# A change to a kernel

A Trainium2 kernel in raw Bass. Each change is traced through the code before it is run; then its result is given, and at the end why.

## The inputs

From the reference program:

~~~python
kernel_name = 'mk_prb_d1_jaxref_r4_d9dd17'
~~~

The reference program's inputs, by name, type and shape:

~~~text
L0_attn_x: float32 [8, 1024, 256]
L0_attn_Wq: float32 [256, 256]
L0_attn_Wk: float32 [128, 256]
L0_attn_Wv: float32 [128, 256]
L0_attn_Wo: float32 [256, 256]
L0_attn_bo: float32 [256]
L0_ffn_weight_q: int8 [256, 256]
L0_ffn_weight_scale: float32 [256]
L0_ffn_bias: float32 [256]
~~~

## The kernel

This version passes the check below. Parts that the changes do not touch are left out, as marked.

~~~python
from contextlib import ExitStack
import numpy as np
import concourse.bass as bass
import concourse.mybir as mybir
from concourse.alu_op_type import AluOpType as ALU
F32 = mybir.dt.float32
BF16 = mybir.dt.bfloat16
I8 = mybir.dt.int8
I32 = mybir.dt.int32
ACT = mybir.ActivationFunctionType
AX_X = mybir.AxisListType.X
P = 128
BATCH, SEQ, EMBED = 8, 1024, 256
HEADS, KV_HEADS, HEAD_DIM = 16, 8, 16
GROUP = HEADS // KV_HEADS
TOKENS = BATCH * SEQ
TILES = TOKENS // P
UNITS = BATCH * KV_HEADS
BLOCKS = SEQ // P
HALF = SEQ // 2
EC = EMBED // P
PARTS = 3
QK_CHUNKS = 3
PAIRS = ((3, 0, 0, 0, 1), (2, 1, 0, 0, 1), (1, 2, 0, 0, 0))
SPLIT_ROWS = sum(p[0] for p in PAIRS) * HEAD_DIM
ALIBI_ROWS = 3 * BLOCKS
ROW_K = SPLIT_ROWS + ALIBI_ROWS
MAX_ROWS = 2
COL_K = ROW_K + MAX_ROWS
# ... lines 30 to 32 left out
Q_MAX = 127.0
# ... lines 34 to 39 stand in the diff
PBUFS = 4
SLOTS = 2 * BLOCKS
ROW_SET = 3 + 1 + GROUP * 3 + 1
COL_SET = ROW_SET + GROUP * MAX_ROWS
def alibi_rows():
    tok = np.arange(SEQ)
    block, inside = tok // P, tok % P
# ... lines 47 to 53 stand in the diff
    dist = -abs(np.arange(P)[:, None] - np.arange(P)[None, :]).astype(np.float64)
# ... lines 55 to 57 left out
def build(nc, x, wqk_t, wv_t, wo_t, w8_t, w_scale, bias_attn, bias_lin, q_alibi, k_alibi, diag,
          eye, parts_dram, out):
    ctx = ExitStack()
    with ctx:
        def sb(name, shape, dt=F32):
            return ctx.enter_context(nc.sbuf_tensor(name, shape, dt))
        def sem(name):
            return ctx.enter_context(nc.semaphore(name))
        wqk = sb("wqk", [P, EC, QK_CHUNKS * P])
        wv = sb("wv", [P, EC, P])
        wo = sb("wo", [P, EC, EMBED])
        w8_words = sb("w8_words", [P, EC, EMBED // 4], I32)
        w8 = sb("w8", [P, EC, EMBED], BF16)
        wscale = sb("wscale", [P, EMBED])
        bias = sb("bias", [P, EMBED])
        bias2 = sb("bias2", [P, EMBED])
        eye_f = sb("eye_f", [P, P])
        eye_b = sb("eye_b", [P, P], BF16)
        half_pow = sb("half_pow", [P, 1])
        base = sb("base", [P, RING, EMBED])
# ... lines 78 to 80 left out
        xn = sb("xn", [P, 2, EMBED])
# ... lines 82 to 95 stand in the diff
        d_row = sb("d_row", [P, 2, GROUP * P], BF16)
        k_col = sb("k_col", [P, 2, SEQ], BF16)
        q_col = sb("q_col", [P, 2, GROUP, SEQ], BF16)
# ... lines 99 to 101 left out
        neg_max = sb("neg_max", [P, 2, MAX_ROWS * BLOCKS], BF16)
        neg_max_t = sb("neg_max_t", [MAX_ROWS * BLOCKS, 2, P], BF16)
        probs = sb("probs", [P, PBUFS, GROUP, SEQ])
# ... lines 105 to 121 stand in the diff
        xn_ready = sem("xn_ready")
        xscale_ready = sem("xscale_ready")
        xq_ready = sem("xq_ready")
        xn_turned = sem("xn_turned")
        xn_t_ready = sem("xn_t_ready")
        qkv_made = sem("qkv_made")
# ... lines 128 to 134 stand in the diff
        lin_made = sem("lin_made")
        lin_scaled = sem("lin_scaled")
        base_ready = sem("base_ready")
# ... lines 138 to 140 left out
        row_scores = sem("row_scores")
# ... lines 142 to 144 left out
        max_t_ready = sem("max_t_ready")
# ... lines 146 to 151 left out
        att_normed = sem("att_normed")
        att_tile_ready = sem("att_tile_ready")
        att_turned = sem("att_turned")
        att_t_ready = sem("att_t_ready")
# ... lines 156 to 162 stand in the diff
            eng.wait_ge(s, value)
        def wait_apart(eng, s, value):
            if isinstance(value, int) and value <= 0:
                return
            if not isinstance(value, int):
                eng.wait_ge(consts_loaded, CONSTS)
            eng.wait_ge(s, value)
# ... lines 170 to 178 left out
        def run_units(eng, unit):
            for first, end, prep, prev, proj, row_heads, row_set in SEGMENTS:
                flags = dict(prep=prep, prev=prev, proj=proj, row_heads=row_heads, row_set=row_set)
                if end - first == 1:
                    unit(first, first % 2, flags)
                else:
                    assert (end - first) % 2 == 0
# ... lines 186 to 202 stand in the diff
        @block.sync
        def _(sp):
            def load_x(t):
                sp.dma_start(base[:, bass.ds(t % RING, 1), :].rearrange("p a d -> p (a d)"),
# ... lines 207 to 213 stand in the diff
            def load_set(u, k_dst, q_dst, d_dst, k_rows, done):
                g, tok = u % KV_HEADS, (u // KV_HEADS) * SEQ
# ... lines 216 to 239 left out
            def place_max(u, par, e):
                wait_apart(sp, max_t_ready, GROUP * u + e + 1)
                for m in range(MAX_ROWS):
                    sp.dma_start(q_col[ROW_K + m:ROW_K + m + 1, par, e, :].rearrange(
# ... lines 244 to 306 stand in the diff
        def _(pool):
# ... lines 308 to 310 left out
            pool.wait_ge(consts_loaded, CONSTS)
# ... lines 312 to 314 left out
            def find_rstd(t, par):
                wait_apart(pool, stats_ready, 2 * (t + 1))
                wait_apart(pool, xn_ready, t - 1)
                pool.tensor_scalar(rstd[:, par, 0:1], mean_var[:, par, 1:2], LN_EPS, 1.0, ALU.add,
                                   ALU.mult).then_inc(rstd_ready, 1)
# ... lines 320 to 392 stand in the diff
                dve.bn_aggr(mean_var[:, par, :], stats[:, par, :]).then_inc(stats_ready, 1)
            def normalise(t, par):
                dve.wait_ge(stats_ready, 2 * t + 2)
                dve.wait_ge(rstd_ready, 2 * (t + 1))
                wait(dve, xq_ready, 3 * (t - 1))
                wait(dve, xn_turned, t - 1)
                dve.tensor_scalar(xn[:, par, :], x_at(t), mean_var[:, par, 0:1], rstd[:, par, 1:2],
                                  ALU.subtract, ALU.mult).then_inc(xn_ready, 1)
            def find_scale(t, par):
                dve.wait_ge(xn_ready, t + 1)
                wait(dve, lin_scaled, t - 1)
                dve.tensor_reduce(amax[:, par, :], xn[:, par, :], AX_X, ALU.max,
                                  apply_absolute_value=True).then_inc(xscale_ready, 1)
                dve.wait_ge(xscale_ready, 3 * t + 1)
                dve.tensor_scalar(xscale[:, par, :], amax[:, par, :], Q_EPS, 1.0 / Q_MAX, ALU.max,
# ... lines 408 to 424 stand in the diff
                    wait(dve, max_split, 2 * (n - 1))
                dve.tensor_reduce(row_max[:, e, qb:qb + 1], ps_row[qb % 2][:, :], AX_X,
                                  ALU.max).then_inc(row_max_found, 1)
            def split_max(n, e):
                dve.wait_ge(row_max_found, BLOCKS * (n + 1))
                wait(dve, max_turned, n - 1)
                dve.tensor_scalar(neg_max[:, e, 0:BLOCKS], row_max[:, e, :], -1.0, None,
                                  ALU.mult).then_inc(max_split, 1)
                dve.wait_ge(max_split, 2 * n + 1)
                dve.scalar_tensor_tensor(out=neg_max[:, e, BLOCKS:2 * BLOCKS], in0=row_max[:, e, :],
# ... lines 435 to 443 stand in the diff
                turned = ps_work[:, :].rearrange("p (s e h c) -> p e h s c", s=4, e=GROUP, h=2)
                dve.reciprocal(rsum[:, :, :],
                               ps_work[:, :].rearrange("p (s j c) -> p s j c", s=4, j=4)[
                                   :, :, :, HEAD_DIM:HEAD_DIM + 1].rearrange(
                                       "p s j c -> p s (j c)")).then_inc(rsum_ready, 1)
                dve.wait_ge(rsum_ready, u + 1)
                for e in range(GROUP):
                    dst = att[:, bass.ds(u // KV_HEADS % 2 * BLOCKS, BLOCKS),
                              bass.ds(u % KV_HEADS * GROUP * HEAD_DIM + e * HEAD_DIM, HEAD_DIM)]
                    sums = rsum[:, :, 2 * e:2 * e + 2].rearrange("p s h -> p h s").unsqueeze(3)
                    dve.tensor_tensor(dst.rearrange("p (h s) c -> p h s c", h=2),
# ... lines 455 to 466 stand in the diff
                for s in range(SLOTS):
                    if s < BLOCKS and f["row_heads"] >= 1:
                        reduce_block(GROUP * u + 3, 1, s)
# ... lines 470 to 533 stand in the diff
                    wait(act, pv_done, BLOCKS * u + c - PBUFS + 1)
                for h in range(2):
                    act.wait_ge(col_scores, 2 * SLOTS * u + 2 * s + h + 1)
                    act.activation(probs[:, c % PBUFS, e, h * HALF:(h + 1) * HALF], ps_col[h][:, :],
                                   ACT.Exp, scale=SCALE).then_inc(exp_done, 1)
            def keep_pv(u):
# ... lines 540 to 549 stand in the diff
                for s in range(SLOTS):
# ... lines 551 to 615 stand in the diff
                q = q_row[0:ROW_K, par, e, qb * P:(qb + 1) * P]
                for h in range(2):
                    here = ps_row[qb % 2][:, h * HALF:(h + 1) * HALF]
                    mm = pe.matmul(here, q, k_row[0:ROW_K, par, h * HALF:(h + 1) * HALF], start=True,
                                   stop=(h != diag_half))
                    if h == diag_half:
                        mm = pe.matmul(here[:, diag_at:diag_at + P], eye_b[:, :],
                                       d_row[:, par, e * P:(e + 1) * P], start=False, stop=True)
# ... lines 624 to 643 stand in the diff
                k = k_col[0:COL_K, par, c * P:(c + 1) * P]
                for h in range(2):
                    wait(pe, exp_done, 2 * SLOTS * u + 2 * s + h - 1)
# ... lines 647 to 652 left out
            def pv_block(u, par, c):
# ... lines 654 to 661 left out
                mm.then_inc(pv_done, 1)
            def turn_pv(u):
                pe.wait_ge(pv_copied, u + 1)
                for s in range(4):
# ... lines 666 to 685 stand in the diff
                    col_block(u, par, s)
                    if s < BLOCKS and f["row_heads"] >= 1:
                        row_block(GROUP * u + 3, 1 - par, 1, s)
                    if s >= BLOCKS and f["row_heads"] >= 2:
                        if s == BLOCKS:
                            wait_row_set(u + 2, par)
                        row_block(GROUP * u + 4, par, 0, s - BLOCKS)
                    if s == 1 and f["prev"]:
# ... lines 694 to 750 stand in the diff
# ... lines 751 to 771 left out
    parts_dram = nc.dram_tensor("parts_dram", (QK_CHUNKS * P, PARTS, TOKENS), BF16).ap()
# ... lines 773 to 776 left out
~~~

## The check

Each version is built for the chip and then run in the instruction-level simulator with its race detector on. The run must end, and the outputs must be finite and agree with the reference within bounds. A version can fail by a data race, a semaphore race, a deadlock, NaN or inf, wrong values, a read of memory that it has not written, or a refusal by the build. The simulator fills memory that was never written with NaN and refuses most reads of bytes that still belong to an earlier tile.

## Change 1, to the kernel above

~~~diff
--- before.py
+++ after.py
@@ -34,6 +34,8 @@
 ROUND = 12582912.0
 SCALE = HEAD_DIM ** -0.5
 PREP_AHEAD = 11
+FIRST_TILES = 9
+BULK_TILES = 8
 OUT_BEHIND = 9
 RING = 32
 ATT_RING = 16
@@ -47,7 +49,7 @@
     onehot = (block[None, :] == np.arange(BLOCKS)[:, None]).astype(np.float64)
     far = np.arange(BLOCKS)[:, None] - block[None, :]
     q = np.stack([2.0 ** -(1 + e) * np.concatenate([onehot, onehot, onehot * inside])
-                  for e in range(GROUP)])
+                  for e in range(GROUP)], 1)
     one = np.concatenate([-float(P) * abs(far), np.sign(far) * inside[None, :], -np.sign(far) * 1.0])
     k = np.stack([np.concatenate([4.0 ** -g * one, np.ones((MAX_ROWS, SEQ))])
                   for g in range(KV_HEADS)])
@@ -82,14 +84,14 @@
         amax = sb("amax", [P, 2, 1])
         xscale = sb("xscale", [P, 2, 1])
         xinv = sb("xinv", [P, 2, 1])
+        xclip = sb("xclip", [P, EMBED])
         xround = sb("xround", [P, EMBED])
-        xint = sb("xint", [P, EMBED])
         xq = sb("xq", [P, 2, EMBED], BF16)
         xn_t = sb("xn_t", [P, EC, P])
         xq_t = sb("xq_t", [P, EC, P], BF16)
-        rest = sb("rest", [P, QK_CHUNKS * P])
+        rest = sb("rest", [P, 2, QK_CHUNKS * P])
         parts = sb("parts", [P, 2, PARTS, QK_CHUNKS * P], BF16)
-        lin = sb("lin", [P, EMBED])
+        lin = sb("lin", [P, 2, EMBED])
         v_all = sb("v_all", [P, RING, P])
         k_row = sb("k_row", [P, 2, SEQ], BF16)
         q_row = sb("q_row", [P, 2, GROUP, SEQ], BF16)
@@ -105,17 +107,20 @@
         pv_out = sb("pv_out", [P, HALF])
         rsum = sb("rsum", [P, 4, 4])
         att = sb("att", [P, ATT_RING, EMBED])
-        att_tile = sb("att_tile", [P, EMBED])
-        att_t = sb("att_t", [P, EC, P])
+        att_tile = sb("att_tile", [P, 2, EMBED])
+        att_t = sb("att_t", [P, 2, EC, P])
         out_tile = sb("out_tile", [P, 2, EMBED])
         ps_row = [ctx.enter_context(nc.psum_tensor(f"ps_row{i}", [P, SEQ], F32)) for i in range(2)]
         ps_col = [ctx.enter_context(nc.psum_tensor(f"ps_col{i}", [P, HALF], F32)) for i in range(2)]
         ps_pv = ctx.enter_context(nc.psum_tensor("ps_pv", [P, HALF], F32))
         ps_work = ctx.enter_context(nc.psum_tensor("ps_work", [P, HALF], F32))
-        work_b = ps_work[:, :].bitcast(BF16)
+        early = [(ps_row[i][:, 0:HALF], ps_row[i][:, HALF:SEQ]) for i in range(2)]
+        work = (ps_work[:, :], ps_work[:, :])
         consts_loaded = sem("consts_loaded")
+        alibi_loaded = sem("alibi_loaded")
         consts_made = sem("consts_made")
         w8_ready = sem("w8_ready")
+        first_x_loaded = [sem(f"first_x_loaded{i}") for i in range(2)]
         x_loaded = sem("x_loaded")
         stats_ready = sem("stats_ready")
         rstd_ready = sem("rstd_ready")
@@ -128,7 +133,8 @@
         v_kept = sem("v_kept")
         high_ready = sem("high_ready")
         rest_ready = sem("rest_ready")
-        parts_ready = sem("parts_ready")
+        middle_ready = sem("middle_ready")
+        low_ready = sem("low_ready")
         parts_stored = sem("parts_stored")
         xq_turned = sem("xq_turned")
         xq_t_ready = sem("xq_t_ready")
@@ -156,7 +162,8 @@
         projected = sem("projected")
         out_ready = sem("out_ready")
         out_stored = [sem(f"out_stored{i}") for i in range(2)]
-        CONSTS = 16 * 16
+        CONSTS = 16 * 8
+        ALIBI = 16 * 2
         def wait(eng, s, value):
             if isinstance(value, int) and value <= 0:
                 return
@@ -186,17 +193,14 @@
                     with eng.Fori(first, end - 1, 2) as u0:
                         for j in range(2):
                             unit(u0 + j, (first + j) % 2, flags)
-        def prepare_first(eng, prepare):
-            prepare(0, 0)
-            with eng.Fori(1, PREP_AHEAD - 1, 2) as t0:
+        def staggered(eng, first, end, step):
+            step(first, None, first % 2)
+            step(first + 1, first, (first + 1) % 2)
+            with eng.Fori(first + 2, end - 2, 2) as t0:
                 for j in range(2):
-                    prepare(t0 + j, (1 + j) % 2)
-        def project_last(eng, project):
-            first = UNITS - OUT_BEHIND
-            with eng.Fori(first, TILES - 1, 2) as t0:
-                for j in range(2):
-                    project(t0 + j, (first + j) % 2)
-            project(TILES - 1, (TILES - 1) % 2)
+                    step(t0 + j, t0 + j - 1, (first + j) % 2)
+            step(end - 1, end - 2, (end - 1) % 2)
+            step(None, end - 1, end % 2)
         def bank_half(block):
             return block // (BLOCKS // 2), (block % (BLOCKS // 2)) * P
         block = ctx.enter_context(nc.Block())
@@ -207,7 +211,7 @@
                              x[bass.ds(t * P, P), :]).then_inc(x_loaded, 16)
             def store_parts(t, par):
                 wait_apart(sp, parts_stored, 16 * QK_CHUNKS * t)
-                wait_apart(sp, parts_ready, 2 * (t + 1))
+                wait_apart(sp, low_ready, t + 1)
                 for c in range(QK_CHUNKS):
                     sp.dma_start(parts_dram[c * P:(c + 1) * P, :, bass.ds(t * P, P)],
                                  parts[:, par, :, c * P:(c + 1) * P]).then_inc(parts_stored, 16)
@@ -244,63 +248,74 @@
                         "p (a r) -> p a r", a=BLOCKS),
                         neg_max_t[m * BLOCKS:(m + 1) * BLOCKS, e, :]).then_inc(
                             col_set_loaded[par], 16)
-            for dst, src in ((wqk, wqk_t), (wv, wv_t), (wo, wo_t), (w8_words, w8_t)):
+            sp.dma_start(base[:, 0, :], x[0:P, :]).then_inc(first_x_loaded[0], 16)
+            sp.dma_start(eye_f[:, :], eye).then_inc(consts_loaded, 16)
+            sp.dma_start(base[:, 1:BULK_TILES, :],
+                         x[P:BULK_TILES * P, :].rearrange("(t p) d -> p t d", p=P)).then_inc(
+                             first_x_loaded[1], 16)
+            for dst, src in ((wqk, wqk_t), (wv, wv_t), (w8_words, w8_t), (wo, wo_t)):
                 sp.dma_start(dst[:, :, :], src.rearrange("(c p) n -> p c n", p=P)).then_inc(
                     consts_loaded, 16)
             for dst, src in ((wscale, w_scale), (bias, bias_attn), (bias2, bias_lin)):
                 sp.dma_start(dst[:, :], src.unsqueeze(0).broadcast_to([P, EMBED])).then_inc(
                     consts_loaded, 16)
-            sp.dma_start(eye_f[:, :], eye).then_inc(consts_loaded, 16)
-            for s in range(2):
-                for e in range(GROUP):
-                    for dst in (q_row, q_col):
-                        sp.dma_start(dst[SPLIT_ROWS:ROW_K, s, e, :], q_alibi[e]).then_inc(
-                            consts_loaded, 16)
-            load_x(0)
-            def prepare(t, par):
-                wait_apart(sp, x_loaded, 16 * (t + 1))
-                load_x(t + 1)
-                store_parts(t, par)
-            prepare_first(sp, prepare)
-            wait_apart(sp, parts_stored, 16 * QK_CHUNKS * PREP_AHEAD)
+            load_x(BULK_TILES)
+            for dst in (q_row, q_col):
+                sp.dma_start(dst[SPLIT_ROWS:ROW_K, :, :, :].rearrange("r s e n -> r s (e n)"),
+                             q_alibi.rearrange("r e n -> r (e n)").unsqueeze(1).broadcast_to(
+                                 [ALIBI_ROWS, 2, GROUP * SEQ])).then_inc(alibi_loaded, 16)
+            def next_x(t):
+                wait_apart(sp, x_loaded, 16 * (t - BULK_TILES))
+                load_x(t)
+            store_parts(0, 0)
+            with sp.Fori(1, BULK_TILES - 2, 2) as t0:
+                for j in range(2):
+                    store_parts(t0 + j, (1 + j) % 2)
+            store_parts(BULK_TILES - 1, (BULK_TILES - 1) % 2)
+            sp.wait_ge(parts_stored, 16 * QK_CHUNKS * BULK_TILES)
             load_row_set(0, 0)
+            next_x(9)
+            store_parts(8, 0)
             load_row_set(1, 1)
             load_col_set(0, 0)
+            next_x(10)
+            store_parts(9, 1)
             place_max(0, 0, 0)
+            store_parts(10, 0)
             place_max(0, 0, 1)
-            wait_apart(sp, row_scores, GROUP * BLOCKS)
+            sp.wait_ge(row_scores, GROUP * BLOCKS)
             load_row_set(2, 0)
             def unit(u, par, f):
                 if f["prep"]:
                     if f["proj"]:
                         wait_apart(sp, out_ready, u - OUT_BEHIND)
-                    wait_apart(sp, x_loaded, 16 * (u + PREP_AHEAD))
-                    if not (isinstance(u, int) and u == 0):
-                        load_x(u + PREP_AHEAD)
+                    next_x(u + PREP_AHEAD)
                 not_last = not (isinstance(u, int) and u == UNITS - 1)
                 if not_last:
                     wait_apart(sp, col_scores, 2 * SLOTS * u)
                     load_col_set(u + 1, 1 - par)
                     place_max(u + 1, 1 - par, 0)
-                if f["prep"]:
-                    store_parts(u + PREP_AHEAD, (par + PREP_AHEAD) % 2)
+                if f["proj"]:
+                    store_out(u - OUT_BEHIND, (par + OUT_BEHIND) % 2)
                 if not_last:
                     place_max(u + 1, 1 - par, 1)
                 if f["row_set"]:
                     wait_apart(sp, row_scores, BLOCKS * GROUP * (u + 2))
-                    if f["prep"]:
-                        wait_apart(sp, parts_stored, 16 * QK_CHUNKS * (u + PREP_AHEAD))
-                    else:
-                        wait_apart(sp, parts_stored, 16 * QK_CHUNKS * TILES)
+                    wait_apart(sp, parts_stored,
+                               16 * QK_CHUNKS * (u + PREP_AHEAD if f["prep"] else TILES))
                     load_row_set(u + 3, 1 - par)
-                if f["proj"]:
-                    store_out(u - OUT_BEHIND, (par + OUT_BEHIND) % 2)
+                if f["prep"]:
+                    store_parts(u + PREP_AHEAD, (par + PREP_AHEAD) % 2)
             def store_out(t, par):
                 wait_apart(sp, out_ready, t + 1)
                 sp.dma_start(out[bass.ds(t * P, P), :], out_tile[:, par, :]).then_inc(
                     out_stored[par], 16)
             run_units(sp, unit)
-            project_last(sp, store_out)
+            first = TILES - OUT_BEHIND
+            with sp.Fori(first, TILES - 2, 2) as t0:
+                for j in range(2):
+                    store_out(t0 + j, (first + j) % 2)
+            store_out(TILES - 1, (TILES - 1) % 2)
             for s in out_stored:
                 wait_apart(sp, s, 16 * TILES // 2)
         @block.gpsimd
@@ -320,73 +335,64 @@
                 wait_apart(pool, rstd_ready, 2 * t + 1)
                 pool.tensor_tensor(rstd[:, par, 1:2], rstd[:, par, 0:1], half_pow[:, :],
                                    ALU.pow).then_inc(rstd_ready, 1)
-            def quantise(t, par):
-                wait_apart(pool, xscale_ready, 3 * (t + 1))
-                wait_apart(pool, xq_ready, 3 * t)
-                pool.tensor_scalar(xround[:, :], xn[:, par, :], xinv[:, par, :], ROUND, ALU.mult,
-                                   ALU.add).then_inc(xq_ready, 1)
-                wait_apart(pool, xq_ready, 3 * t + 1)
-                pool.tensor_scalar(xint[:, :], xround[:, :], -ROUND, 1.0, ALU.add,
-                                   ALU.mult).then_inc(xq_ready, 1)
-                wait_apart(pool, xq_ready, 3 * t + 2)
-                wait_apart(pool, xq_turned, t - 1)
-                pool.tensor_scalar(xq[:, par, :], xint[:, :], Q_MAX, -Q_MAX - 1, ALU.min,
-                                   ALU.max).then_inc(xq_ready, 1)
-            def split_rest(t, par):
-                wait_apart(pool, rest_ready, t + 1)
-                wait_apart(pool, parts_stored, 16 * QK_CHUNKS * (t - 1))
-                pool.tensor_copy(parts[:, par, 1, :], rest[:, :]).then_inc(parts_ready, 1)
-                wait_apart(pool, parts_ready, 2 * t + 1)
-                pool.tensor_tensor(parts[:, par, 2, :], rest[:, :], parts[:, par, 1, :],
-                                   ALU.subtract).then_inc(parts_ready, 1)
-            def add_linear(t):
+            def find_low(t, par):
+                wait_apart(pool, middle_ready, t + 1)
+                pool.tensor_tensor(parts[:, par, 2, :], rest[:, par, :], parts[:, par, 1, :],
+                                   ALU.subtract).then_inc(low_ready, 1)
+            def add_linear(t, par):
+                here = base[:, bass.ds(t % RING, 1), :].rearrange("p a d -> p (a d)")
                 wait_apart(pool, lin_scaled, t + 1)
-                here = base[:, bass.ds(t % RING, 1), :].rearrange("p a d -> p (a d)")
-                pool.tensor_tensor(lin[:, :], lin[:, :], wscale[:, :], ALU.mult).then_inc(
-                    base_ready, 1)
                 pool.tensor_tensor(here, here, bias[:, :], ALU.add).then_inc(base_ready, 1)
-                wait_apart(pool, base_ready, 3 * t + 2)
-                pool.tensor_tensor(here, here, lin[:, :], ALU.add).then_inc(base_ready, 1)
+                wait_apart(pool, base_ready, 2 * t + 1)
+                pool.tensor_tensor(here, here, lin[:, par, :], ALU.add).then_inc(base_ready, 1)
             def gather_v(u, par):
                 wait_apart(pool, pv_done, BLOCKS * (u - 1))
                 src = v_all[:, bass.ds((u // KV_HEADS) % (RING // BLOCKS) * BLOCKS, BLOCKS),
                             bass.ds(u % KV_HEADS * HEAD_DIM, HEAD_DIM)]
                 pool.tensor_copy(v_unit[:, par, :, 0:HEAD_DIM], src).then_inc(v_unit_ready, 1)
-            def take_att(t):
-                wait_apart(pool, att_turned, t)
-                pool.tensor_copy(att_tile[:, :], att[:, bass.ds(t % ATT_RING, 1), :].rearrange(
+            def take_att(t, par):
+                pool.tensor_copy(att_tile[:, par, :], att[:, bass.ds(t % ATT_RING, 1), :].rearrange(
                     "p a d -> p (a d)")).then_inc(att_tile_ready, 1)
-            def prepare(t, par):
-                find_rstd(t, par)
-                quantise(t, par)
-                split_rest(t, par)
-                add_linear(t)
-            prepare_first(pool, prepare)
-            wait_apart(pool, v_kept, BLOCKS)
+            find_rstd(0, 0)
+            find_rstd(1, 1)
+            def first_step(new, old, par):
+                if new is not None and not (isinstance(new, int) and new + 1 < 2):
+                    find_rstd(new + 1, 1 - par)
+                if old is not None:
+                    find_low(old, 1 - par)
+                    add_linear(old, 1 - par)
+            staggered(pool, 0, FIRST_TILES, first_step)
+            for t in range(FIRST_TILES, PREP_AHEAD):
+                if t > FIRST_TILES:
+                    find_rstd(t, t % 2)
+                find_low(t, t % 2)
+                add_linear(t, t % 2)
             gather_v(0, 0)
             def unit(u, par, f):
+                t, tpar = u + PREP_AHEAD, (par + PREP_AHEAD) % 2
+                if f["proj"]:
+                    wait_apart(pool, att_normed, GROUP * (u - 1))
+                    wait_apart(pool, att_turned, u - OUT_BEHIND)
+                    take_att(u - OUT_BEHIND, (par + OUT_BEHIND) % 2)
                 if not (isinstance(u, int) and u == UNITS - 1):
                     wait_apart(pool, v_kept, u + PREP_AHEAD if f["prep"] else TILES)
                     gather_v(u + 1, 1 - par)
-                if f["proj"]:
-                    wait_apart(pool, att_normed, GROUP * (u - 1))
-                    take_att(u - OUT_BEHIND)
                 if f["prep"]:
-                    prepare(u + PREP_AHEAD, (par + PREP_AHEAD) % 2)
+                    find_rstd(t, tpar)
+                    find_low(t, tpar)
+                    add_linear(t, tpar)
             run_units(pool, unit)
-            def last(t, par):
-                wait_apart(pool, att_normed, GROUP * UNITS)
-                take_att(t)
-            project_last(pool, last)
+            def last_step(new, old, par):
+                if new is not None:
+                    wait_apart(pool, att_normed, GROUP * UNITS)
+                    wait_apart(pool, att_turned, new - 1)
+                    take_att(new, par)
+            staggered(pool, TILES - OUT_BEHIND, TILES, last_step)
         @block.vector
         def _(dve):
-            dve.wait_ge(consts_loaded, CONSTS)
-            dve.tensor_copy(w8[:, :, :], w8_words[:, :, :].bitcast(I8)).then_inc(w8_ready, 1)
-            dve.tensor_copy(eye_b[:, :], eye_f[:, :]).then_inc(w8_ready, 1)
             def x_at(t):
                 return base[:, bass.ds(t % RING, 1), :].rearrange("p a d -> p (a d)")
             def find_stats(t, par):
-                dve.wait_ge(x_loaded, 16 * (t + 1))
                 wait(dve, rstd_ready, 2 * (t - 1))
                 dve.bn_stats(stats[:, par, :], x_at(t)).then_inc(stats_ready, 1)
                 wait_apart(dve, stats_ready, 2 * t + 1)
@@ -408,17 +414,52 @@
                                   ALU.mult).then_inc(xscale_ready, 1)
                 dve.wait_ge(xscale_ready, 3 * t + 2)
                 dve.reciprocal(xinv[:, par, :], xscale[:, par, :]).then_inc(xscale_ready, 1)
-            def find_rest(t, par):
+            def quantise(t, par):
+                dve.wait_ge(xscale_ready, 3 * (t + 1))
+                wait(dve, xq_ready, 3 * t)
+                dve.tensor_scalar(xclip[:, :], xn[:, par, :], xinv[:, par, :], Q_MAX, ALU.mult,
+                                  ALU.min).then_inc(xq_ready, 1)
+                dve.wait_ge(xq_ready, 3 * t + 1)
+                dve.tensor_scalar(xround[:, :], xclip[:, :], -Q_MAX - 1, ROUND, ALU.max,
+                                  ALU.add).then_inc(xq_ready, 1)
+                dve.wait_ge(xq_ready, 3 * t + 2)
+                wait(dve, xq_turned, t - 1)
+                dve.tensor_scalar(xq[:, par, :], xround[:, :], -ROUND, None,
+                                  ALU.add).then_inc(xq_ready, 1)
+            def find_rest(t, par, bank):
                 dve.wait_ge(high_ready, t + 1)
-                wait(dve, parts_ready, 2 * t)
-                dve.tensor_tensor(rest[:, :], ps_work[:, 0:QK_CHUNKS * P], parts[:, par, 0, :],
+                wait(dve, low_ready, t - 1)
+                dve.tensor_tensor(rest[:, par, :], bank[:, 0:QK_CHUNKS * P], parts[:, par, 0, :],
                                   ALU.subtract).then_inc(rest_ready, 1)
-            def prepare(t, par):
-                find_stats(t, par)
-                normalise(t, par)
-                find_scale(t, par)
-                find_rest(t, par)
-            prepare_first(dve, prepare)
+                dve.wait_ge(rest_ready, t + 1)
+                dve.tensor_copy(parts[:, par, 1, :], rest[:, par, :]).then_inc(middle_ready, 1)
+            def scale_lin(t, par, bank):
+                dve.wait_ge(lin_made, t + 1)
+                wait(dve, base_ready, 2 * (t - 1))
+                dve.scalar_tensor_tensor(out=lin[:, par, :], in0=bank[:, 0:EMBED],
+                                         scalar=xscale[:, par, :], in1=wscale[:, :], op0=ALU.mult,
+                                         op1=ALU.mult).then_inc(lin_scaled, 1)
+            dve.wait_ge(first_x_loaded[0], 16)
+            find_stats(0, 0)
+            dve.wait_ge(first_x_loaded[1], 16)
+            find_stats(1, 1)
+            dve.wait_ge(consts_loaded, CONSTS)
+            dve.tensor_copy(eye_b[:, :], eye_f[:, :]).then_inc(w8_ready, 1)
+            dve.tensor_copy(w8[:, :, :], w8_words[:, :, :].bitcast(I8)).then_inc(w8_ready, 1)
+            dve.wait_ge(x_loaded, 2 * 16)
+            def first_step(new, old, par):
+                if new is not None:
+                    normalise(new, par)
+                    if not (isinstance(new, int) and new == 0):
+                        find_stats(new + 1, 1 - par)
+                if old is not None:
+                    find_rest(old, 1 - par, early[1 - par][1])
+                if new is not None:
+                    find_scale(new, par)
+                    quantise(new, par)
+                if old is not None:
+                    scale_lin(old, 1 - par, early[1 - par][0])
+            staggered(dve, 0, FIRST_TILES, first_step)
             def reduce_block(n, e, qb):
                 dve.wait_ge(row_scores, BLOCKS * n + qb + 1)
                 if qb == 0:
@@ -435,9 +476,22 @@
                                          scalar=-1.0, in1=neg_max[:, e, 0:BLOCKS], op0=ALU.mult,
                                          op1=ALU.subtract).then_inc(max_split, 1)
             for n in range(3):
+                t = FIRST_TILES + n
                 for qb in range(BLOCKS):
                     reduce_block(n, n % 2, qb)
+                    if t < PREP_AHEAD:
+                        if qb == 0 and n > 0:
+                            dve.wait_ge(x_loaded, 16 * (t - BULK_TILES + 1))
+                            find_stats(t, t % 2)
+                        if qb == 1:
+                            normalise(t, t % 2)
+                            find_scale(t, t % 2)
+                            quantise(t, t % 2)
+                        if qb == 5:
+                            find_rest(t, t % 2, work[1])
                 split_max(n, n % 2)
+                if t < PREP_AHEAD:
+                    scale_lin(t, t % 2, work[0])
             def norm(u):
                 dve.wait_ge(pv_turned, u + 1)
                 wait(dve, att_normed, GROUP * u)
@@ -455,12 +509,12 @@
                                       turned[:, e, :, :, 0:HEAD_DIM],
                                       sums.broadcast_to([P, 2, 4, HEAD_DIM]),
                                       ALU.mult).then_inc(att_normed, 1)
-            def finish(t, par):
+            def finish(t, par, bank):
                 dve.wait_ge(projected, t + 1)
-                dve.wait_ge(base_ready, 3 * (t + 1))
+                dve.wait_ge(base_ready, 2 * (t + 1))
                 stored = (t - par) // 2
                 wait(dve, out_stored[par], 16 * stored)
-                dve.tensor_tensor(out_tile[:, par, :], ps_work[:, 0:EMBED], x_at(t),
+                dve.tensor_tensor(out_tile[:, par, :], bank[:, 0:EMBED], x_at(t),
                                   ALU.add).then_inc(out_ready, 1)
             def unit(u, par, f):
                 t, tpar = u + PREP_AHEAD, (par + PREP_AHEAD) % 2
@@ -470,64 +524,72 @@
                     if s >= BLOCKS and f["row_heads"] >= 2:
                         reduce_block(GROUP * u + 4, 0, s - BLOCKS)
                     if s == 2 and f["prep"]:
+                        wait(dve, x_loaded, 16 * (t - BULK_TILES + 1))
                         find_stats(t, tpar)
-                    if s == 3 and f["prep"]:
+                    if s == 3 and f["prev"]:
+                        norm(u - 1)
+                    if s == 4 and f["prep"]:
                         normalise(t, tpar)
-                    if s == 4 and f["prev"]:
-                        norm(u - 1)
                     if s == 5 and f["prep"]:
                         find_scale(t, tpar)
-                    if s == 7 and f["prep"]:
-                        find_rest(t, tpar)
+                    if s == 6 and f["prep"]:
+                        quantise(t, tpar)
                     if s == 7 and f["row_heads"] >= 1:
                         split_max(GROUP * u + 3, 1)
+                    if s == 7 and f["proj"]:
+                        finish(u - OUT_BEHIND, (par + OUT_BEHIND) % 2, work[1])
+                    if s == 11 and f["prep"]:
+                        find_rest(t, tpar, work[1])
                     if s == 15 and f["row_heads"] >= 2:
                         split_max(GROUP * u + 4, 0)
-                    if s == 15 and f["proj"]:
-                        finish(u - OUT_BEHIND, (par + OUT_BEHIND) % 2)
+                    if s == 15 and f["prep"]:
+                        scale_lin(t, tpar, work[0])
             run_units(dve, unit)
             norm(UNITS - 1)
-            project_last(dve, finish)
+            def last_step(new, old, par):
+                if old is not None:
+                    finish(old, 1 - par, early[1 - par][1])
+            staggered(dve, TILES - OUT_BEHIND, TILES, last_step)
         @block.scalar
         def _(act):
-            def keep_xn_t(t):
+            def keep_xn_t(t, bank):
                 act.wait_ge(xn_turned, t + 1)
                 wait(act, qkv_made, t)
-                act.activation(xn_t[:, :, :].rearrange("p c n -> p (c n)"), ps_work[:, 0:EMBED],
+                act.activation(xn_t[:, :, :].rearrange("p c n -> p (c n)"), bank[:, 0:EMBED],
                                ACT.Copy).then_inc(xn_t_ready, 1)
-            def keep_qkv(t, par):
+            def keep_qkv(t, par, bank):
                 act.wait_ge(qkv_made, t + 1)
                 act.activation(v_all[:, bass.ds(t % RING, 1), :].rearrange("p a d -> p (a d)"),
-                               ps_work[:, QK_CHUNKS * P:], ACT.Copy).then_inc(v_kept, 1)
+                               bank[:, QK_CHUNKS * P:], ACT.Copy).then_inc(v_kept, 1)
                 wait(act, parts_stored, 16 * QK_CHUNKS * (t - 1))
-                act.activation(parts[:, par, 0, :], ps_work[:, 0:QK_CHUNKS * P],
+                act.activation(parts[:, par, 0, :], bank[:, 0:QK_CHUNKS * P],
                                ACT.Copy).then_inc(high_ready, 1)
-            def keep_xq_t(t):
+            def keep_xq_t(t, bank):
                 act.wait_ge(xq_turned, t + 1)
                 wait(act, lin_made, t)
-                act.activation(xq_t[:, :, :].rearrange("p c n -> p (c n)"), work_b[:, 0:EMBED],
-                               ACT.Copy).then_inc(xq_t_ready, 1)
-            def keep_lin(t, par):
-                act.wait_ge(lin_made, t + 1)
-                act.wait_ge(xscale_ready, 3 * t + 2)
-                wait(act, base_ready, 3 * t)
-                act.activation(lin[:, :], ps_work[:, 0:EMBED], ACT.Copy,
-                               scale=xscale[:, par, :]).then_inc(lin_scaled, 1)
-            def prepare(t, par):
-                keep_xn_t(t)
-                keep_qkv(t, par)
-                keep_xq_t(t)
-                keep_lin(t, par)
-            prepare_first(act, prepare)
+                act.activation(xq_t[:, :, :].rearrange("p c n -> p (c n)"),
+                               bank.bitcast(BF16)[:, 0:EMBED], ACT.Copy).then_inc(xq_t_ready, 1)
+            def first_step(new, old, par):
+                if new is not None:
+                    keep_xn_t(new, early[par][0])
+                if old is not None:
+                    keep_xq_t(old, early[1 - par][0])
+                if new is not None:
+                    keep_qkv(new, par, early[par][1])
+            staggered(act, 0, FIRST_TILES, first_step)
             def keep_max_t(u, par, e):
                 act.wait_ge(max_turned, GROUP * u + e + 1)
                 if not (isinstance(u, int) and u == 0):
                     act.wait_ge(col_set_loaded[1 - par],
                                 16 * COL_SET * ((u - 1 - (1 - par)) // 2 + 1))
-                act.activation(neg_max_t[:, e, :], work_b[0:MAX_ROWS * BLOCKS, 0:P],
-                               ACT.Copy).then_inc(max_t_ready, 1)
-            keep_max_t(0, 0, 0)
-            keep_max_t(0, 0, 1)
+                act.activation(neg_max_t[:, e, :], work[0].bitcast(BF16)[
+                    0:MAX_ROWS * BLOCKS, 0:P], ACT.Copy).then_inc(max_t_ready, 1)
+            for n in range(2):
+                t = FIRST_TILES + n
+                keep_xn_t(t, work[0])
+                keep_qkv(t, t % 2, work[1])
+                keep_xq_t(t, work[0])
+                keep_max_t(0, 0, n)
             def exps(u, s):
                 c, e = s // GROUP, s % GROUP
                 if e == 0:
@@ -540,10 +602,9 @@
                 act.wait_ge(pv_done, BLOCKS * (u + 1))
                 wait(act, pv_turned, u)
                 act.activation(pv_out[:, :], ps_pv[:, :], ACT.Copy).then_inc(pv_copied, 1)
-            def keep_att_t(t):
+            def keep_att_t(t, par, bank):
                 act.wait_ge(att_turned, t + 1)
-                wait(act, projected, t)
-                act.activation(att_t[:, :, :].rearrange("p c n -> p (c n)"), ps_work[:, 0:EMBED],
+                act.activation(att_t[:, par, :, :].rearrange("p c n -> p (c n)"), bank[:, 0:EMBED],
                                ACT.Copy).then_inc(att_t_ready, 1)
             def unit(u, par, f):
                 t, tpar = u + PREP_AHEAD, (par + PREP_AHEAD) % 2
@@ -551,65 +612,72 @@
                     if s == 2 and f["prev"]:
                         keep_pv(u - 1)
                     exps(u, s)
-                    if s == 1 and not (isinstance(u, int) and u == UNITS - 1):
+                    if s == 0 and not (isinstance(u, int) and u == UNITS - 1):
                         keep_max_t(u + 1, 1 - par, 0)
-                    if s == 5 and f["prep"]:
-                        keep_xn_t(t)
-                    if s == 6 and f["prep"]:
-                        keep_qkv(t, tpar)
+                    if s == 4 and f["proj"]:
+                        wait(act, projected, u - OUT_BEHIND)
+                        keep_att_t(u - OUT_BEHIND, (par + OUT_BEHIND) % 2, work[0])
                     if s == 8 and f["prep"]:
-                        keep_xq_t(t)
+                        keep_xn_t(t, work[0])
                     if s == 9 and f["row_heads"] >= 1:
                         keep_max_t(u + 1, 1 - par, 1)
                     if s == 10 and f["prep"]:
-                        keep_lin(t, tpar)
-                    if s == 12 and f["proj"]:
-                        keep_att_t(u - OUT_BEHIND)
+                        keep_qkv(t, tpar, work[1])
+                    if s == 12 and f["prep"]:
+                        keep_xq_t(t, work[0])
             run_units(act, unit)
             keep_pv(UNITS - 1)
-            project_last(act, lambda t, par: keep_att_t(t))
+            def last_step(new, old, par):
+                if new is not None:
+                    wait(act, projected, new - 1)
+                    keep_att_t(new, par, early[par][0])
+            staggered(act, TILES - OUT_BEHIND, TILES, last_step)
         @block.tensor
         def _(pe):
-            def turn_xn(t, par):
+            def turn_xn(t, par, bank):
                 pe.wait_ge(xn_ready, t + 1)
                 for c in range(EC):
-                    mm = pe.transpose(ps_work[:, c * P:(c + 1) * P], xn[:, par, c * P:(c + 1) * P],
+                    mm = pe.transpose(bank[:, c * P:(c + 1) * P], xn[:, par, c * P:(c + 1) * P],
                                       eye_f[:, :])
                 mm.then_inc(xn_turned, 1)
-            def make_qkv(t):
+            def make_qkv(t, bank):
                 pe.wait_ge(xn_t_ready, t + 1)
                 for m in range(QK_CHUNKS):
                     for c in range(EC):
-                        pe.matmul(ps_work[:, m * P:(m + 1) * P], wqk[:, c, m * P:(m + 1) * P],
+                        pe.matmul(bank[:, m * P:(m + 1) * P], wqk[:, c, m * P:(m + 1) * P],
                                   xn_t[:, c, :], start=(c == 0), stop=(c == EC - 1))
                 for c in range(EC):
-                    mm = pe.matmul(ps_work[:, QK_CHUNKS * P:], xn_t[:, c, :], wv[:, c, :],
+                    mm = pe.matmul(bank[:, QK_CHUNKS * P:], xn_t[:, c, :], wv[:, c, :],
                                    start=(c == 0), stop=(c == EC - 1))
                 mm.then_inc(qkv_made, 1)
-            def turn_xq(t, par):
+            def turn_xq(t, par, bank):
                 pe.wait_ge(xq_ready, 3 * (t + 1))
                 for c in range(EC):
-                    mm = pe.transpose(work_b[:, c * P:(c + 1) * P], xq[:, par, c * P:(c + 1) * P],
-                                      eye_b[:, :])
+                    mm = pe.transpose(bank.bitcast(BF16)[:, c * P:(c + 1) * P],
+                                      xq[:, par, c * P:(c + 1) * P], eye_b[:, :])
                 mm.then_inc(xq_turned, 1)
-            def make_lin(t):
+            def make_lin(t, bank):
                 pe.wait_ge(xq_t_ready, t + 1)
                 for c in range(EC):
-                    mm = pe.matmul(ps_work[:, 0:EMBED], xq_t[:, c, :], w8[:, c, :], start=(c == 0),
+                    mm = pe.matmul(bank[:, 0:EMBED], xq_t[:, c, :], w8[:, c, :], start=(c == 0),
                                    stop=(c == EC - 1))
                 mm.then_inc(lin_made, 1)
             def free_after_max(n):
                 wait(pe, max_t_ready, n)
             pe.wait_ge(consts_loaded, CONSTS)
             pe.wait_ge(w8_ready, 2)
-            def prepare(t, par):
-                wait(pe, lin_scaled, t)
-                turn_xn(t, par)
-                make_qkv(t)
-                pe.wait_ge(rest_ready, t + 1)
-                turn_xq(t, par)
-                make_lin(t)
-            prepare_first(pe, prepare)
+            def first_step(new, old, par):
+                if new is not None:
+                    wait(pe, lin_scaled, new - 1)
+                    turn_xn(new, par, early[par][0])
+                if old is not None:
+                    turn_xq(old, 1 - par, early[1 - par][0])
+                if new is not None:
+                    wait(pe, rest_ready, new - 1)
+                    make_qkv(new, early[par][1])
+                if old is not None:
+                    make_lin(old, early[1 - par][0])
+            staggered(pe, 0, FIRST_TILES, first_step)
             def row_block(n, par, e, qb):
                 wait(pe, row_max_found, BLOCKS * n + qb - 1)
                 diag_half, diag_at = bank_half(qb)
@@ -624,20 +692,34 @@
                 mm.then_inc(row_scores, 1)
             def turn_max(n, e):
                 pe.wait_ge(max_split, 2 * (n + 1))
-                pe.transpose(work_b[0:MAX_ROWS * BLOCKS, 0:P], neg_max[:, e, :],
+                pe.transpose(work[0].bitcast(BF16)[0:MAX_ROWS * BLOCKS, 0:P], neg_max[:, e, :],
                              eye_b[:, :]).then_inc(max_turned, 1)
             def wait_row_set(u, par):
                 pe.wait_ge(row_set_loaded[par], 16 * ROW_SET * ((u - par) // 2 + 1))
-            pe.wait_ge(lin_scaled, PREP_AHEAD)
+            pe.wait_ge(lin_scaled, FIRST_TILES)
+            pe.wait_ge(rest_ready, FIRST_TILES)
+            pe.wait_ge(alibi_loaded, ALIBI)
             wait_row_set(0, 0)
             for n in range(3):
+                t = FIRST_TILES + n
                 if n == 2:
                     wait_row_set(1, 1)
                 for qb in range(BLOCKS):
                     row_block(n, n // 2, n % 2, qb)
-                if n < 2:
-                    free_after_max(n)
-                    turn_max(n, n % 2)
+                    if qb == 0 and n > 0:
+                        pe.wait_ge(lin_scaled, t)
+                        turn_max(n - 1, (n - 1) % 2)
+                    if t < PREP_AHEAD:
+                        if qb == 3:
+                            free_after_max(n)
+                            turn_xn(t, t % 2, work[0])
+                        if qb == 4:
+                            make_qkv(t, work[1])
+                        if qb == 6:
+                            pe.wait_ge(rest_ready, t + 1)
+                            turn_xq(t, t % 2, work[0])
+                        if qb == 7:
+                            make_lin(t, work[0])
             def col_block(u, par, s):
                 c, e = s // GROUP, s % GROUP
                 diag_half, diag_at = bank_half(c)
@@ -666,20 +748,21 @@
                     mm = pe.transpose(ps_work[:, s * P:(s + 1) * P], pv_out[:, s * P:(s + 1) * P],
                                       eye_f[:, :])
                 mm.then_inc(pv_turned, 1)
-            def turn_att(t):
+            def turn_att(t, par, bank):
                 pe.wait_ge(att_tile_ready, t + 1)
                 for c in range(EC):
-                    mm = pe.transpose(ps_work[:, c * P:(c + 1) * P], att_tile[:, c * P:(c + 1) * P],
+                    mm = pe.transpose(bank[:, c * P:(c + 1) * P], att_tile[:, par, c * P:(c + 1) * P],
                                       eye_f[:, :])
                 mm.then_inc(att_turned, 1)
-            def project(t):
+            def project(t, par, bank):
                 pe.wait_ge(att_t_ready, t + 1)
                 for c in range(EC):
-                    mm = pe.matmul(ps_work[:, 0:EMBED], att_t[:, c, :], wo[:, c, :], start=(c == 0),
-                                   stop=(c == EC - 1))
+                    mm = pe.matmul(bank[:, 0:EMBED], att_t[:, par, c, :], wo[:, c, :],
+                                   start=(c == 0), stop=(c == EC - 1))
                 mm.then_inc(projected, 1)
             def unit(u, par, f):
                 t, tpar = u + PREP_AHEAD, (par + PREP_AHEAD) % 2
+                before = u - OUT_BEHIND, (par + OUT_BEHIND) % 2
                 for s in range(SLOTS):
                     if s == 0:
                         pe.wait_ge(col_set_loaded[par], 16 * COL_SET * ((u - par) // 2 + 1))
@@ -694,57 +777,52 @@
                         pv_block(u - 1, 1 - par, BLOCKS - 1)
                     if s >= 3 and s % 2:
                         pv_block(u, par, (s - 3) // 2)
-                    if s == 1 and not (isinstance(u, int) and u == UNITS - 1):
-                        if f["proj"]:
-                            wait(pe, out_ready, u - OUT_BEHIND)
-                        elif f["prep"]:
-                            pe.wait_ge(lin_scaled, u + PREP_AHEAD)
+                    if s == 0 and not (isinstance(u, int) and u == UNITS - 1):
+                        pe.wait_ge(lin_scaled, u + PREP_AHEAD if f["prep"] else TILES)
                         free_after_max(GROUP * u + 2)
                         turn_max(GROUP * u + 2, 0)
-                    if s == 3 and f["prev"]:
-                        wait(pe, out_ready, u - OUT_BEHIND if f["proj"] else 0)
+                    if s == 2 and f["prev"]:
                         free_after_max(GROUP * u + 3 if not (isinstance(u, int) and u == UNITS - 1)
                                        else GROUP * u + 2)
                         turn_pv(u - 1)
-                    if s == 5 and f["prep"]:
-                        free_after_max(GROUP * u + 3)
-                        if f["prev"]:
+                    if s == 4 and f["proj"]:
+                        pe.wait_ge(att_normed, GROUP * u)
+                        turn_att(*before, work[0])
+                    if s == 6 and f["proj"]:
+                        project(*before, work[1])
+                    if s == 8 and f["prep"]:
+                        if f["proj"]:
+                            pe.wait_ge(out_ready, u - OUT_BEHIND + 1)
+                        elif f["prev"]:
                             pe.wait_ge(att_normed, GROUP * u)
-                        turn_xn(t, tpar)
-                    if s == 6 and f["prep"]:
-                        make_qkv(t)
-                    if s == 8 and f["prep"]:
-                        pe.wait_ge(rest_ready, t + 1)
-                        turn_xq(t, tpar)
+                        else:
+                            free_after_max(GROUP * u + 3)
+                        turn_xn(t, tpar, work[0])
                     if s == 9 and f["row_heads"] >= 1:
                         if f["prep"]:
-                            pe.wait_ge(xq_t_ready, t + 1)
-                        elif f["prev"]:
-                            pe.wait_ge(att_normed, GROUP * u)
+                            pe.wait_ge(xn_t_ready, t + 1)
+                        else:
+                            pe.wait_ge(out_ready, u - OUT_BEHIND + 1)
                         turn_max(GROUP * u + 3, 1)
                     if s == 10 and f["prep"]:
                         free_after_max(GROUP * u + 4)
-                        make_lin(t)
-                    if s == 12 and f["proj"]:
-                        if f["prep"]:
-                            pe.wait_ge(lin_scaled, t + 1)
-                        elif f["row_heads"] >= 1:
-                            free_after_max(GROUP * u + 4)
-                        else:
-                            pe.wait_ge(att_normed, GROUP * u)
-                        turn_att(u - OUT_BEHIND)
-                    if s == 14 and f["proj"]:
-                        project(u - OUT_BEHIND)
+                        make_qkv(t, work[1])
+                    if s == 12 and f["prep"]:
+                        pe.wait_ge(rest_ready, t + 1)
+                        turn_xq(t, tpar, work[0])
+                    if s == 14 and f["prep"]:
+                        make_lin(t, work[0])
             run_units(pe, unit)
             pv_block(UNITS - 1, (UNITS - 1) % 2, BLOCKS - 1)
             pe.wait_ge(out_ready, UNITS - OUT_BEHIND)
             turn_pv(UNITS - 1)
-            pe.wait_ge(att_normed, GROUP * UNITS)
-            def last(t, par):
-                pe.wait_ge(out_ready, t)
-                turn_att(t)
-                project(t)
-            project_last(pe, last)
+            def last_step(new, old, par):
+                if new is not None:
+                    turn_att(new, par, early[par][0])
+                if old is not None:
+                    wait(pe, out_ready, old - 1)
+                    project(old, 1 - par, early[1 - par][1])
+            staggered(pe, TILES - OUT_BEHIND, TILES, last_step)
 def kernel(**inputs):
     import concourse.bacc as bacc
     from concourse.bass_utils import run_bass_kernel_spmd
~~~

### Trace

1. The hunks in order.
 - Constants: FIRST_TILES 9 and BULK_TILES 8. `q_alibi` is stacked on axis 1, giving (rows, GROUP, SEQ).
 - SBUF: `xint` becomes `xclip`; `rest`, `lin`, `att_tile`, `att_t` get two slots.
 - PSUM: `early` is four one-bank halves of ps_row; `work` is ps_work twice, so one bank under two names.
 - Semaphores: alibi_loaded, first_x_loaded[2], middle_ready, low_ready; CONSTS is 128 and ALIBI 32.
 - `staggered` replaces prepare_first and project_last.
 - sync: bulk x load, new order of stores and loads.
 - gpsimd: quantise and the middle part leave; find_low, a two-step add_linear and a later take_att arrive.
 - vector: quantise, find_rest with the middle copy, scale_lin.
 - scalar: keep_lin leaves. tensor: new slots and new waits.

2. Constants count. Before the x load, eye_f gives 1; wqk, wv, w8_words, wo give 4; wscale, bias, bias2 give 3. That is 8 DMAs, 128 = CONSTS. ALIBI is two DMAs, 32. half_pow and other memsets sit on left-out lines. The q_alibi destination is [48... rows] by s by (e n): ROW_K-SPLIT_ROWS = 24 rows, 2 by 2048; the source is broadcast [24, 2, 2048]. Shapes agree. The declared DRAM shape of q_alibi lies in left-out lines, presumably taken from the array.

3. `staggered(0, 9)`. step(0,None,0), step(1,0,1), Fori(2,7,2): t0 = 2,4,6 with j=0,1 gives t=2..7, par (2+j)%2. Then step(8,7,0) and step(None,8,1). Every tile occurs once as new and once as old, with old parity 1-par: old 8, par 1, gives 0. For the tail, first 55, end 64: step(55,None,1), step(56,55,0), Fori(57,62,2) gives 57..62, step(63,62,1), step(None,63,0). Old 63 has parity 1. Correct.

4. x loads. Tile 0 and tiles 1..7 use first_x_loaded; load_x(8) makes x_loaded 16. next_x(9) waits x_loaded 16*(1), loads: 32. next_x(10) waits 32, then 48. In units next_x(11) waits 16*3 = 48. The vector wait for tile t is 16*(t-7): t=9 needs 32, t=10 needs 48, t=11 needs 64. Each is the full count through tile t, loaded serially, so it is sound.

5. Can vector reach x_loaded 2*16 before the opening loop? `dve.wait_ge(x_loaded, 2 * 16)` stands before `staggered(dve, 0, FIRST_TILES, first_step)`. The second increment is next_x(9). On sync, before it come store_parts(0..7), `sp.wait_ge(parts_stored, 16 * QK_CHUNKS * BULK_TILES)` and load_row_set(0,0). store_parts(0) contains `wait_apart(sp, low_ready, t + 1)`, that is low_ready 1. low_ready comes from find_low(0) on gpsimd, which waits middle_ready 1, which vector issues in find_rest(0) inside the same staggered loop, after the x_loaded wait. That looks circular: does any other line raise x_loaded early? The printed lines with x_loaded increments are load_x only; load_x calls printed are load_x(BULK_TILES) once and next_x.

6. Test of the order on sync. `load_x(BULK_TILES)` is printed after the constants, then the two alibi DMAs, then `def next_x`, then store_parts(0, 0). The first next_x is `next_x(9)`, after load_row_set(0, 0). Lines 207 to 213 show load_x with `.then_inc(x_loaded, 16)` and one DMA; so before store_parts(0) x_loaded can reach only 16. The earlier loads use first_x_loaded[0] and [1], not x_loaded. The wait for 32 therefore needs next_x(9), which needs low_ready, which needs vector past this wait.

7. Is tile 9 really needed there? In first_step find_stats(new+1) for new=8 asks for tile 9's x: stats of tile 9 are computed inside the loop's step(8,7). So the wait of 32 is for tile 9, and n=0 in the row loop omits find_stats for t=9 accordingly. The wait is deliberate, yet the load sits behind eight tiles' stores. Could another engine issue load_x? It is defined inside the sync block; the left-out 216 to 239 lie between load_set and place_max, where load_row_set and load_col_set live, and are unchanged. load_row_set(0,0) runs only after the parts_stored wait anyway, so even an increment there would come too late. Lines 308 to 314 on gpsimd are unchanged, and in the passing code x_loaded was counted exactly 16 per tile, so no further increment can hide there.

8. Confirm low_ready cannot rise otherwise. find_low: `wait_apart(pool, middle_ready, t + 1)`; middle_ready increments only on `dve.tensor_copy(parts[:, par, 1, :], rest[:, par, :]).then_inc(middle_ready, 1)`, in find_rest, first called in step(1,0) of vector. Vector has executed only find_stats(0), find_stats(1), eye_b, w8. So low_ready is 0, sync stands at store_parts(0), vector at x_loaded 32 with 16: a cycle of waits that runs through gpsimd, on every schedule. The Trainium skill's hang page names an unsatisfiable set of semaphore waits as a usual cause of a hang.

9. Remaining places. PSUM in the opening: scale_lin(old) reads early[1-par][0], and PE waits lin_scaled new-1 before turn_xn(new) into early[par][0]; new-2 was that half's last user, so new-1 counts suffice. make_qkv(new) waits rest_ready new-1, while v_kept's read precedes high_ready on the in-order scalar queue. The row loop's waits for lin_scaled and rest_ready 9 cover ps_row. In units work[0] and work[1] are the same bank: turn_att, project after att_t_ready, finish at s=7, then turn_xn after out_ready. turn_max at s=9 waits xn_t_ready; make_qkv waits free_after_max 2u+4; turn_xq waits rest_ready. These close.

10. Could something earlier fail before the hang? find_stats(0) on vector has no constant dependence. gpsimd's consts wait is met. find_rstd(0) waits stats_ready 2, find_rstd(1) stats_ready 4; both met. rstd parity 0 and 1 are separate slots. PE waits xn_ready 1 and scalar xn_turned 1. A race or a build refusal in the executed prefix is not seen: `dve.tensor_scalar` with a None second operand already occurs in split_max, and the new PSUM reads take one PSUM input each.

11. Forecast. The cycle between vector's `wait_ge(x_loaded, 2 * 16)` and sync's store_parts(0) ahead of next_x(9) is certain on every schedule and is met before any opening tile is normalised. The run should stop there, with every other engine waiting behind the two.

Verdict before the run: it deadlocks (chance of passing: 4 in 100).

### Result

The version deadlocked.

~~~text
DeadlockException: Deadlock detected!
simulate(): machine quiescent with 43 timeline(s) still parked — deadlock:
  core 0 I-1567: parked on SemWait { wait: SyncWait { sync_type: semaphore, id: 107, ant_name: Some("stats_ready"), wait_mode: sem_ge_imm, wait_value: Some(6), wait_reg: None }, receive_overhead_ns: 8 }
  core 0 I-2159: parked on SemWait { wait: SyncWait { sync_type: semaphore, id: 106, ant_name: Some("x_loaded"), wait_mode: sem_ge_imm, wait_value: Some(32), wait_reg: None }, receive_overhead_ns: 11 }
  core 0 I-3891: parked on SemWait { wait: SyncWait { sync_type: semaphore, id: 112, ant_name: Some("xn_turned"), wait_mode: sem_ge_imm, wait_value: Some(1), wait_reg: None }, receive_overhead_ns: 8 }
  core 0 I-5560: parked on SemWait { wait: SyncWait { sync_type: semaphore, id: 109, ant_name: Some("xn_ready"), wait_mode: sem_ge_imm, wait_value: Some(1), wait_reg: None }, receive_overhead_ns: 29 }
[cut]
~~~

## Trying a fix

Steps 5 to 8 found this. I-2159, parked on x_loaded at 32, is vector's wait before the opening loop; stats_ready 6, xn_turned 1 and xn_ready 1 starve behind it. Tile 9's load must precede store_parts(0, 0), since its stats belong to that loop.

~~~diff
--- before.py
+++ after.py
@@ -268,4 +268,5 @@
                 wait_apart(sp, x_loaded, 16 * (t - BULK_TILES))
                 load_x(t)
+            next_x(9)
             store_parts(0, 0)
             with sp.Fori(1, BULK_TILES - 2, 2) as t0:
@@ -275,5 +276,4 @@
             sp.wait_ge(parts_stored, 16 * QK_CHUNKS * BULK_TILES)
             load_row_set(0, 0)
-            next_x(9)
             store_parts(8, 0)
             load_row_set(1, 1)
~~~

Now next_x(9) waits only for x_loaded 16 from load_x(8), then brings 32 with no need of vector. The total stays the same, next_x(10) still waits for 32, and slot 9 of the ring of 32 is still unused. The main risk is a second fault in the many new PSUM and slot waits, or in left-out lines, that the early stop hid; the printed waits close when followed through loop, units and tail. Chance of passing: 82 in 100.

The patched version passed the check.

The pass confirms that the early load frees the queues and that no second fault blocks this check; the patched version was not run on a chip. The patch cures the fault; of the change it gives up only that stores start without `next_x(9)`'s wait for tile 8's load. "must precede store_parts(0, 0)" holds while vector waits ahead of its loop: with a wait for only tile `new + 1`'s load beside `find_stats(new + 1, 1 - par)`, the load could follow `store_parts` of tile 6.

## Why change 1 failed

The rule comes from the code: a wait whose increment lies behind itself cannot end. In the earlier passing kernel `load_x(t + 1)` was issued ahead of `store_parts(t, par)`, so no load stood behind its own consumer. A chip would hang too (not run); the Trainium skill's page on debugging hangs lists unsatisfiable semaphore waits as a cause.

The trace in hindsight. The forecast was right, and steps 5 to 8 decided it. Two details beside that chain are false, without bearing on the forecast: step 2 starts the `q_alibi` rows at 48, while `SPLIT_ROWS` is (3 + 2 + 1) * 16 = 96, and step 1 calls `take_att` later, while in the gpsimd unit it now stands ahead of `gather_v`.

Step 2 left the declared `q_alibi` shape to left-out lines, and step 7 inferred that lines 216 to 239 and 308 to 314 hide no increment; the parked wait for 32 settles step 7. The failing run ends too early to test step 9, though the patched version passed with that PSUM scheme unchanged. The trace named no second fault.

To carry over. When work is reordered, in a prologue or elsewhere, so that a consumer waits for a later load, list what the issuing queue must wait for before it reaches that load, and follow each of those waits back to see whether it needs the consumer itself.
